# Two transformer layers: linear attention, LoRA feed-forward, top-64 attention, routed experts

A Trainium2 kernel in raw Bass, and a series of changes to it. Each change is traced through the code, then its result is given.

The kernel runs two layers over 2048 tokens: linear attention with a LoRA feed-forward, then top-64 attention over 16 heads with memory keys, followed by a routed expert feed-forward. The top-64 part works in 64 groups of four heads: TensorE fills score banks, ScalarE drains them into the three-deep ring `S`, counts entries above a cut and takes exponents, and VectorE finds the pivot, the 64th-largest value `thr` and the mask `F`. Where the pivot method leaves a row uncertain, `doubt` is set and a `dve.If` recomputes the threshold with eight rounds of `max`, with `match_replace` between them. TensorE then multiplies by the values into `bank[7]`, and VectorE divides and adds the heads into `ACC`. Semaphores, and drains inside that branch, order the work: `link` and `mark` count Vector instructions on `s_dve` against the build-time counter `done[0]`, while `s_cut`, `s_cnt`, `s_lose`, `s_yb` and `s_acc` order work across engines.

## The inputs

The reference program's inputs, by name, type and shape:

~~~text
L0_attn_x: float32 [1, 2048, 128]
L0_attn_W_qkv: float32 [128, 384]
L0_attn_b_qkv: float32 [384]
L0_attn_W_proj: float32 [128, 128]
L0_attn_b_proj: float32 [128]
L0_ffn_wi: float32 [512, 128]
L0_ffn_bi: float32 [512]
L0_ffn_wo: float32 [128, 512]
L0_ffn_bo: float32 [128]
L0_ffn_lora_A: float32 [8, 16, 128]
L0_ffn_lora_B: float32 [8, 512, 16]
L0_ffn_gate_w: float32 [8, 128]
L0_ffn_gate_b: float32 [8]
L1_attn_Wq: float32 [128, 1024]
L1_attn_Wkv: float32 [128, 2048]
L1_attn_Wo: float32 [1024, 128]
L1_attn_bo: float32 [128]
L1_attn_pre_proj: float32 [16, 16]
L1_attn_post_proj: float32 [16, 16]
L1_attn_mem_k: float32 [16, 16, 64]
L1_attn_mem_v: float32 [16, 16, 64]
L1_ffn_ln_w: float32 [128]
L1_ffn_ln_b: float32 [128]
L1_ffn_router_w: float32 [128, 8]
L1_ffn_gate_w: float32 [8, 128, 256]
L1_ffn_up_w: float32 [8, 128, 256]
L1_ffn_down_w: float32 [8, 256, 128]
L1_ffn_sh_gate: float32 [128, 256]
L1_ffn_sh_up: float32 [128, 256]
L1_ffn_sh_down: float32 [256, 128]
~~~

## The kernel

This version passes the check below. Parts that the changes do not touch are left out, as marked.

~~~python
from contextlib import ExitStack
import concourse.bass as bass
from concourse import mybir
ALU = mybir.AluOpType
ACT = mybir.ActivationFunctionType
AX = mybir.AxisListType
F32 = mybir.dt.float32
P = 128
TOK = 2048
NT = TOK // P
E0 = 8
FF = 512
H1, DH, MEM, TOPK = 16, 64, 16, 64
INNER = H1 * DH
UNITS = NT * H1
WIDE = MEM + TOK
FI = 256
EPS = 1e-5
LOW = 2.0 ** -30
FILL = -1.0
NS = 3
SC = 1024
BIG_ = 2.0 ** 90
RANGE = 60000.0
NEAR = 2.0 ** -11
CH = 16
HALF = 2.0 ** 23
CUT = 56
CONSTS = 4 + 2 * E0 + 9
GU = 4
NG = UNITS // GU
F16 = mybir.dt.float16
BF16 = mybir.dt.bfloat16
_INS = ['L0_attn_x', 'L0_attn_W_qkv', 'L0_attn_b_qkv', 'L0_ffn_wi', 'L0_ffn_bi', 'L0_ffn_wo', 'L0_ffn_bo',
        'L0_ffn_lora_A', 'L0_ffn_lora_B', 'L0_ffn_gate_w', 'L0_ffn_gate_b', 'L1_attn_Wq', 'L1_attn_Wkv', 'L1_attn_Wo',
        'L1_attn_bo', 'L1_attn_pre_proj', 'L1_attn_mem_k', 'L1_attn_mem_v', 'L1_ffn_ln_w', 'L1_ffn_ln_b',
        'L1_ffn_router_w', 'L1_ffn_gate_w', 'L1_ffn_up_w', 'L1_ffn_down_w', 'L1_ffn_sh_gate', 'L1_ffn_sh_up',
        'L1_ffn_sh_down']
def wide(t):
    return MEM + P * (t + 1)
def slots(t):
    return -(-P * (t + 1) // SC)
def lists(row, n, c):
    k = n // 64 + (4 * c < n % 64)
    return bass.AP(tensor=row.tensor, offset=row.offset + 4 * c, ap=[list(row.ap[0]), [64, k], [1, 4]])
class Fills:
    def __init__(self):
        self.names, self.engine = [], []
    def add(self, name, engine):
        self.names.append(name)
        self.engine.append(engine)
    def index(self, name):
        return self.names.index(name)
    def drained(self, n):
        return self.engine[:n + 1].count(self.engine[n])
def plan_fills():
    f = Fills()
# ... lines 58 to 94 left out
def plan_slots():
    names = [("q", 0, 0, 0)]
    for k in range(NG):
        names.append(("m", k, 0, 0))
        for i in range(GU):
            if i == GU - 1 and k + 1 < NG:
                names.append(("q", k + 1, 0, 0))
            names += [("s", k, i, c) for c in range(slots(k // 4))]
    return names
def plan_turns():
    names = []
    for k in range(NG):
        names += [("p", k, j) for j in range(k // 4 + 1)]
        names.append(("m", k, 0))
    return names
# ... lines 110 to 116 left out
    def up(n):
        for i in range(2):
            f.add(("g", *divmod(n, 4), i), "act")
            f.add(("u", *divmod(n, 4), i), "dve")
# ... lines 121 to 126 left out
def build(nc, out, x, Wqkv, bqkv, wi, bi, wo, bo0, loraA, loraB, gate_w, gate_b, Wq, Wkv, Wo, bo1, pre, mem_k, mem_v,
          ln_w, ln_b, router_w, gw1, uw1, dw1, shg, shu, shd):
    fills, ffills = plan_fills(), plan_ffn1()
    with ExitStack() as ctx:
        def sb(name, shape, dt=F32):
            return ctx.enter_context(nc.sbuf_tensor(name, shape, dt))
        def sem(name):
            return ctx.enter_context(nc.semaphore(name))
        X = sb("X", [P, NT, P])
        Y = sb("Y", [P, NT, P])
        hT = sb("hT", [P, TOK])
        R = sb("R", [P, (NS * GU + 2) * WIDE])
        WP = sb("WP", [P, 4096])
        G = sb("G", [P, H1, P])
        Mk = sb("Mk", [P, H1 * MEM])
        qT = sb("qT", [P, 2, GU, P])
        M = sb("M", [P, H1, P])
        MV = sb("MV", [2 * GU * MEM, 2, 512])
# ... lines 145 to 185 left out
        SA = R[:, 0:16512]
        BIG = R[:, 16512:16512 + 12288]
        w0 = WP[:, :]
        PT = WP[:, 0:2048].rearrange("p (r c) -> p r c", r=4)
        ACC = WP[:, 2048:4096].rearrange("p (t c) -> p t c", t=NT)
# ... lines 191 to 201 left out
        kvr = BIG[:, 0:NT * 257].rearrange("p (t c) -> p t c", t=NT)
        pqT = BIG[:, 4112:4112 + TOK]
        pickT = BIG[:, 0:2 * TOK].rearrange("p (k c) -> p k c", k=2)
        mid = BIG[:, 4096:4096 + 8192].rearrange("p (r n c) -> p r n c", r=2, n=8)
        T1 = SA[:, 0:2048]
        T2 = SA[:, 2048:4096]
        pick = SA[:, 0:4096].rearrange("p (k t c) -> p k t c", k=2, t=NT)
        wstage = SA[:, 4096:4096 + 1792]
        wi_r = wstage[:, 0:512].rearrange("p (f c) -> p f c", f=4)
        wo_r = wstage[:, 512:1024]
        lB_r = wstage[:, 1024:1536].rearrange("p (f e r) -> p f e r", f=4, e=E0)
        lA_r = wstage[:, 1536:1664]
        gw_r = wstage[0:E0, 1664:1792]
        Wq_r = SA[:, 6144:7168]
        Wk_r = SA[:, 7168:8192]
        mk_r = SA[0:MEM, 8192:9216]
        Wv_r = SA[:, 9216:10240]
        pre_b = SA[:, 10240:10368].rearrange("p (c k) -> p c k", c=8)
        WqT = SA[:, 4096:5120].rearrange("p (c n) -> p c n", c=8)
        WkT = SA[:, 5120:6144].rearrange("p (c n) -> p c n", c=8)
        mkT = SA[:, 10368:10496].rearrange("p (c m) -> p c m", c=8)
        mv_r = SA[0:MEM, 10496:11520]
        WvT = SA[:, 11520:12544].rearrange("p (c n) -> p c n", c=8)
        mvT = SA[:, 12544:12672].rearrange("p (c m) -> p c m", c=8)
        WvZ = SA[:, 13184:15232].rearrange("p (c e n) -> p c e n", c=8, e=2)
        mvZ = SA[:, 15232:16256].rearrange("p (c e m) -> p c e m", c=8, e=2)
        mkS = SA[:, 2048:4096].rearrange("p (c k m) -> p c k m", c=8, k=H1)
        S = R[:, 0:NS * GU * WIDE].rearrange("p (r i n) -> p r i n", r=NS, i=GU)
        A = R[:, NS * GU * WIDE:(NS * GU + 2) * WIDE].rearrange("p (r n) -> p r n", r=2)
        F = sb("F", [P, GU, WIDE], BF16)
        gw_sb = SA[:, 0:2304].rearrange("p (e i) -> p e i", e=E0 + 1)
        uw_sb = SA[:, 2304:4608].rearrange("p (e i) -> p e i", e=E0 + 1)
        dw_sb = SA[:, 4608:6912].rearrange("p (e i d) -> p e i d", e=E0 + 1, i=2)
        N1 = SA[:, 6912:8960].rearrange("p (t c) -> p t c", t=NT)
        xsT = SA[:, 11008:13056]
        lnw = SA[:, 13056:13312].rearrange("p (a c) -> p a c", a=2)
        sg = BIG[:, 0:2048].rearrange("p (r c) -> p r c", r=4)
        hm = BIG[:, 2048:6144].rearrange("p (r i c) -> p r i c", r=4, i=2)
        XS = BIG[:, 6144:8192].rearrange("p (t c) -> p t c", t=NT)
        WkS = BIG[:, 4096:4096 + 8192].rearrange("p (r c k n) -> p r c k n", r=2, c=8, k=4)
        banks = [ctx.enter_context(nc.psum_tensor(f"bank{n}", [P, 2, 512] if n < 4 and n % 2 == 0 else [P, 512], F32))
                 for n in (0, 2, 4, 5, 6, 7)]
        bank = [banks[0][:, 0, :], banks[0][:, 1, :], banks[1][:, 0, :], banks[1][:, 1, :],
                banks[2][:, :], banks[3][:, :], banks[4][:, :], banks[5][:, :]]
        score = [banks[0][:, :, :].rearrange("p a b -> p (a b)"), banks[1][:, :, :].rearrange("p a b -> p (a b)")]
        s_x, s_w0, s_stage, s_wa, s_wf, s_ln = (sem(n) for n in ("s_x", "s_w0", "s_stage", "s_wa", "s_wf", "s_ln"))
        s_const = sem("s_const")
        s_dve = sem("s_dve")
        s_act = sem("s_act")
        s_pool = sem("s_pool")
        s_fill = sem("s_fill")
        s_drain_a = sem("s_drain_a")
        s_drain_v = sem("s_drain_v")
        s_rows = sem("s_rows")
        s_var = sem("s_var")
        s_std = sem("s_std")
        s_phi_in, s_phi = sem("s_phi_in"), sem("s_phi")
        s_pk, s_pq = sem("s_pk"), sem("s_pq")
        s_kvm = sem("s_kvm")
        s_logit, s_exp = sem("s_logit"), sem("s_exp")
        s_pick = sem("s_pick")
        s_pre, s_WkS, s_mkS, s_G = sem("s_pre"), sem("s_WkS"), sem("s_mkS"), sem("s_G")
        s_out = sem("s_out")
        s_wv, s_ones = sem("s_wv"), sem("s_ones")
        s_sfill, s_sdrain = sem("s_sfill"), sem("s_sdrain")
        s_cut = sem("s_cut")
        s_cnt = sem("s_cnt")
        s_eight = sem("s_eight")
        s_lose = sem("s_lose")
        s_prob = sem("s_prob")
        s_pm = sem("s_pm")
        s_tfill, s_tdrain = sem("s_tfill"), sem("s_tdrain")
        s_pv = sem("s_pv")
        s_zs = sem("s_zs")
        s_yb, s_acc = sem("s_yb"), sem("s_acc")
        s_y1 = sem("s_y1")
        s_sig_in, s_sig = sem("s_sig_in"), sem("s_sig")
        s_ffill, s_fdrain_a, s_fdrain_v = (sem(n) for n in ("s_ffill", "s_fdrain_a", "s_fdrain_v"))
        slot_of = {name: n for n, name in enumerate(plan_slots())}
        turn_of = {name: n for n, name in enumerate(plan_turns())}
        def last_slot(k, i):
            return slot_of["s", k, i, slots(k // 4) - 1]
        def turned(k):
            return turn_of["p", k, k // 4] + 1
        def half(k):
            return slice(GU * MEM * (k % 2), GU * MEM * (k % 2) + GU * MEM)
        def blocks_before(k):
            return sum(j // 4 + 1 for j in range(k))
        block = ctx.enter_context(nc.Block())
        @block.sync
        def _(sp):
            sp.dma_start(X[:, :, :], x[0].rearrange("(t p) c -> p t c", p=P)).then_inc(s_x, 16)
            sp.dma_start(Wqkv_sb, Wqkv).then_inc(s_w0, 16)
            sp.dma_start(wi_r, wi.rearrange("(f p) c -> p f c", p=P)).then_inc(s_stage, 16)
            sp.dma_start(wo_r, wo).then_inc(s_stage, 16)
            for f in range(4):
                sp.dma_start(lB_r[:, f], loraB[:, f * P:(f + 1) * P, :].rearrange("e f r -> f e r")).then_inc(s_stage, 16)
            sp.dma_start(lA_r, loraA.rearrange("e r c -> (e r) c")).then_inc(s_stage, 16)
            sp.dma_start(gw_r, gate_w).then_inc(s_stage, 16)
            sp.wait_ge(s_tfill, turned(NG - 1))
            sp.wait_ge(s_pm, NG)
            sp.dma_start(lnw[:, 0, :], ln_w.rearrange("(a n) -> a n", a=1).to_broadcast([P, P])).then_inc(s_ln, 16)
            sp.dma_start(lnw[:, 1, :], ln_b.rearrange("(a n) -> a n", a=1).to_broadcast([P, P])).then_inc(s_ln, 16)
            sp.dma_start(gw_sb[:, 0:E0, :], gw1.rearrange("e c i -> c e i")).then_inc(s_wf, 16)
            sp.dma_start(uw_sb[:, 0:E0, :], uw1.rearrange("e c i -> c e i")).then_inc(s_wf, 16)
# ... lines 307 to 314 left out
        def _(pool):
# ... lines 316 to 324 left out
            pool.memset(full[:, 1:2], 0.0).then_inc(s_pool, 1)
            pool.memset(place[:, 0:1], 0.0).then_inc(s_const, 1)
            for n in range(E0):
                pool.memset(rank8[:, :, n:n + 1], float(E0 - n)).then_inc(s_const, 1)
                pool.memset(place[:, n + 1:n + 2], float(n + 1)).then_inc(s_const, 1)
            pool.wait_ge(s_pool, 7)
            pool.affine_select(out=ident[:, :], in_=ident[:, :], compare_op=ALU.not_equal, fill=1.0, base=0,
                               pattern=[[-1, P]], channel_multiplier=1).then_inc(s_const, 1)
            pool.affine_select(out=cmask, in_=cmask, compare_op=ALU.is_ge, fill=FILL, base=0,
                               pattern=[[-1, P]], channel_multiplier=1).then_inc(s_pool, 1)
            b3 = bdm[:, :].rearrange("p (b m) -> p b m", b=16)
# ... lines 336 to 340 left out
            for n, fill in ((0, 0.0), (1, FILL / 2)):
                pool.affine_select(out=full[:, n:n + 1], in_=full[:, n:n + 1], compare_op=ALU.is_ge, fill=fill,
                                   base=MEM + 1 - TOPK, pattern=[[0, 1]], channel_multiplier=1).then_inc(s_const, 1)
            pool.wait_ge(s_pool, 10)
            pool.wait_ge(s_const, 4 + 2 * E0 + 4)
# ... lines 346 to 350 left out
            pool.tensor_copy(identb[:, :], ident[:, :]).then_inc(s_const, 1)
            pool.tensor_scalar(nidentb[:, :], ident[:, :], -1.0, None, ALU.mult).then_inc(s_const, 1)
        @block.scalar
        def _(act):
            acts = [0]
            def link(ins):
                acts[0] += 1
                ins.then_inc(s_act, 1)
                act.wait_ge(s_act, acts[0])
            def drain(name, dst, func=ACT.Copy, src=lambda b: b, **kw):
                n = fills.index(name)
                act.wait_ge(s_fill, n + 1)
                act.activation(dst, src(bank[n % 8]), func, **kw).then_inc(s_drain_a, 1)
            def sqrt(n):
                act.wait_ge(s_var, n)
                act.activation(std[:, :], mv[:, :, 1], ACT.Sqrt).then_inc(s_std, 1)
# ... lines 367 to 376 left out
            act.dma_start(mv_r.rearrange("m (h d) -> m h d", h=H1), mem_v.rearrange("h m d -> m h d")).then_inc(s_wa, 16)
            act.dma_start(bob[:, :], bo1.rearrange("(a n) -> a n", a=1).to_broadcast([P, P])).then_inc(s_wa, 16)
            act.dma_start(mk_r.rearrange("m (h d) -> m h d", h=H1), mem_k.rearrange("h m d -> m h d")).then_inc(s_wa, 16)
            act.dma_start(Wo_sb, Wo.rearrange("(c p) n -> p c n", p=P)).then_inc(s_wa, 16)
            for j in range(2):
                act.dma_start(pre_b[DH * j:DH * (j + 1)],
                              pre.rearrange("(c j) k -> j c k", j=2)[j:j + 1].to_broadcast([DH, 8, H1])).then_inc(s_wa, 16)
            sqrt(1)
            for b in range(4):
# ... lines 386 to 397 left out
            act.activation(lAT, bank[n % 8][:, 0:P], ACT.Copy)
            act.activation(gwT[:, :], bank[n % 8][:, P:P + E0], ACT.Copy).then_inc(s_drain_a, 1)
            sqrt(3)
            for b in range(4):
# ... lines 402 to 433 left out
            def drain_slot(name):
# ... lines 435 to 441 left out
                elif kind == "m":
                    if k >= NS:
                        act.wait_ge(s_tfill, turned(k - NS))
                        act.wait_ge(s_pm, k - NS + 1)
                    act.activation(S[:, k % NS, :, 0:MEM], src[:, 0:GU * MEM].rearrange("p (i m) -> p i m", i=GU), ACT.Copy)\
                        .then_inc(s_sdrain, 1)
# ... lines 448 to 451 left out
            def drain_scores(k):
                for name in plan_slots():
                    if name[1] == k and name[0] != "q" or name[0] == "q" and name[1] == k + 1:
                        drain_slot(name)
            def count_above(k, i):
                u = GU * k + i
                n = wide(k // 4)
                if u:
                    act.wait_ge(s_cnt, u)
                act.wait_ge(s_cut, k + 1)
                act.activation(A[:, 0, 0:n], S[:, k % NS, i, 0:n], ACT.Sign, bias=cutb[:, k % 2, i:i + 1], scale=BIG_,
                               accum_out=cnt[:, k % 2, i:i + 1]).then_inc(s_cnt, 1)
            def exponent(k, i):
                n = wide(k // 4)
                act.wait_ge(s_lose, GU * k + i + 1)
                row = S[:, k % NS, i, 0:n]
                act.activation(row, row, ACT.Exp, bias=negm[:, k % 2, i:i + 1], scale=1.0 / LOW).then_inc(s_prob, 1)
            def drain_turn(k, j):
                n, b = turn_of["p", k, j], blocks_before(k) + j
                act.wait_ge(s_tfill, n + 1)
                if b >= 4:
                    act.wait_ge(s_pv, b - 3)
                act.activation(PT[:, b % 4, :], bank[4 + n % 2], ACT.Relu).then_inc(s_tdrain, 1)
            def drain_rest(k):
                n = turn_of["m", k, 0]
                act.wait_ge(s_tfill, n + 1)
                if k:
                    act.wait_ge(s_yb, k)
                act.activation(PmT[half(k), :], bank[4 + n % 2][0:GU * MEM, 0:P], ACT.Copy).then_inc(s_tdrain, 1)
                act.wait_ge(s_pv, blocks_before(k + 1))
                act.activation(Zs[:, :], bank[6], ACT.Copy).then_inc(s_zs, 1)
            drain_slot(("q", 0, 0, 0))
            drain_scores(0)
# ... lines 485 to 503 left out
            def fdrain(name, dst, func=ACT.Copy, **kw):
                n = ffills.index(name)
                act.wait_ge(s_ffill, n + 1)
                act.activation(dst, bank[n % 8], func, **kw).then_inc(s_fdrain_a, 1)
            sqrt(6)
            sqrt(7)
# ... lines 510 to 526 left out
        def _(pe):
            def open_fill(name):
                n = fills.index(name)
                if n >= 8:
                    m = n - 8
                    pe.wait_ge(s_drain_a if fills.engine[m] == "act" else s_drain_v, fills.drained(m))
                return bank[n % 8]
            def turn_rows(which, count, src):
                pe.wait_ge(s_rows, count)
                for b in range(4):
                    k = open_fill((which[0], which[1], b))
                    for i in range(4):
                        last = pe.transpose(k[:, P * i:P * i + P], src[:, 4 * b + i, :], ident[:, :])
                    last.then_inc(s_fill, 1)
# ... lines 541 to 604 left out
            def mids(b):
                for n in range(8):
                    k = open_fill(("mid", b, n))
                    f = n % 4
                    pe.matmul(k, wiT[:, P * f:P * f + P], hT[:, 512 * b:512 * b + 512], start=True, stop=False)
                    pe.matmul(k, lBT[:, P * f:P * f + P], pickT[:, n // 4, 512 * b:512 * b + 512], start=False, stop=True)\
                        .then_inc(s_fill, 1)
# ... lines 612 to 670 left out
            def open_slot(name):
                n = slot_of[name]
                if n >= 2:
                    pe.wait_ge(s_sdrain, n - 1)
                return score[n % 2]
            def queries(k):
                t, g = divmod(k, 4)
                to = open_slot(("q", k, 0, 0))
                for i in range(GU):
                    last = pe.matmul(to[:, P * i:P * i + P], G[:, GU * g + i, :], hT[:, P * t:P * t + P], start=True, stop=True)
                last.then_inc(s_sfill, 1)
            def memories(k):
                t, g = divmod(k, 4)
                to = open_slot(("m", k, 0, 0))
                pe.matmul(to[:, 0:GU * MEM], hT[:, P * t:P * t + P], Mk[:, GU * MEM * g:GU * MEM * g + GU * MEM], start=True,
                          stop=True).then_inc(s_sfill, 1)
# ... lines 687 to 714 left out
            def turn_memory(k):
                n = turn_of["m", k, 0]
                pe.wait_ge(s_tdrain, n - 1)
                pe.wait_ge(s_pm, k + 1)
                pe.transpose(bank[4 + n % 2][0:GU * MEM, 0:P], Pm[:, :, :].rearrange("p i m -> p (i m)"), ident[:, :])\
                    .then_inc(s_tfill, 1)
            def product(k, j):
                pe.wait_ge(s_tdrain, turn_of["p", k, j] + 1)
                if j == 0 and k:
                    pe.wait_ge(s_zs, k)
                pe.matmul(bank[6], Y[:, j, :], PT[:, (blocks_before(k) + j) % 4, :], start=(j == 0), stop=(j == k // 4))\
                    .then_inc(s_pv, 1)
            def values(k):
                t = k // 4
                turn(k, 0)
                for j in range(t + 1):
                    if j < t:
                        turn(k, j + 1)
                    else:
                        turn_memory(k)
                    product(k, j)
            def outputs(k):
                g = k % 4
                pe.wait_ge(s_tdrain, turn_of["m", k, 0] + 1)
                if k:
                    pe.wait_ge(s_acc, k)
                pe.matmul(bank[7], PmT[half(k), :], MV[half(k), g // 2, :], start=True, stop=False, skip_group_check=True)
                pe.wait_ge(s_zs, k + 1)
                for i in range(GU):
                    last = pe.matmul(bank[7][:, P * i:P * i + P], Zs[:, P * i:P * i + P], M[:, GU * g + i, :], start=False,
                                     stop=True, skip_group_check=True)
                last.then_inc(s_yb, 1)
            def group_scores(k, between=None):
                memories(k)
                scores(k, 0)
                if between is not None:
                    outputs(between)
                scores(k, 1)
                scores(k, 2)
                if k + 1 < NG:
                    queries(k + 1)
                scores(k, 3)
# ... lines 757 to 766 left out
            def open_ffill(name):
                n = ffills.index(name)
                if n >= 8:
                    m = n - 8
                    pe.wait_ge(s_fdrain_a if ffills.engine[m] == "act" else s_fdrain_v, ffills.drained(m))
                return bank[n % 8]
            pe.wait_ge(s_rows, 4)
# ... lines 774 to 792 left out
            def up(n):
                e, b = divmod(n, 4)
                src = (xsT if e < E0 else hT[:, :])[:, 512 * b:512 * b + 512]
                for i in range(2):
                    for kind, w in (("g", gw_sb), ("u", uw_sb)):
                        k = open_ffill((kind, e, b, i))
                        pe.matmul(k, w[:, e, P * i:P * i + P], src, start=True, stop=True).then_inc(s_ffill, 1)
            def down(n):
                e, b = divmod(n, 4)
                pe.wait_ge(s_fdrain_v, ffills.drained(ffills.index(("u", e, b, 1))))
                k = open_ffill(("d", e, b))
                for i in range(4):
                    for c in range(2):
                        last = pe.matmul(k[:, P * i:P * i + P], hm[:, n % 4, c, P * i:P * i + P], dw_sb[:, e, c, :],
                                         start=(c == 0), stop=(c == 1))
                last.then_inc(s_ffill, 1)
# ... lines 809 to 814 left out
        def _(dve):
            done = [0]
            def mark(ins):
                done[0] += 1
                ins.then_inc(s_dve, 1)
            def link(ins):
                mark(ins)
                dve.wait_ge(s_dve, done[0])
            norms = [0]
            def normalize(src, dst):
                norms[0] += 1
                for t in range(NT):
                    mark(dve.bn_stats(st6[:, t, :], src[:, t, :]))
                dve.wait_ge(s_dve, done[0])
                for t in range(NT):
                    mark(dve.bn_aggr(mv[:, t, :], st6[:, t, :]))
                dve.wait_ge(s_dve, done[0])
                dve.tensor_scalar(mv[:, :, 1], mv[:, :, 1], EPS, None, ALU.add).then_inc(s_var, 1)
                dve.wait_ge(s_std, norms[0])
                link(dve.reciprocal(rstd[:, :], std[:, :]))
                for t in range(NT):
                    mark(dve.tensor_scalar(dst[:, t, :], src[:, t, :], mv[:, t, 0:1], rstd[:, t:t + 1],
                                           ALU.subtract, ALU.mult))
                dve.wait_ge(s_dve, done[0])
            def drained(name):
                n = fills.index(name)
                dve.wait_ge(s_fill, n + 1)
                return bank[n % 8]
            def bc(ap, n):
                return ap.unsqueeze(len(ap.shape)).to_broadcast(list(ap.shape) + [n])
            T1r = T1.rearrange("p (t c) -> p t c", t=NT)
# ... lines 846 to 848 left out
            for b in range(4):
                k = drained(("q", b))
                dve.tensor_scalar(pqT[:, 512 * b:512 * b + 512], k, bcol[:, 0:1], None, ALU.add).then_inc(s_drain_v, 1)
            keys = kvr[:, :, 0:P]
            dve.wait_ge(s_drain_a, fills.drained(fills.index(("kv", 7))))
            dve.tensor_scalar(T1r, keys, 0.0, None, ALU.min).then_inc(s_phi_in, 1)
            dve.wait_ge(s_drain_v, 4)
            dve.tensor_scalar(T2, pqT, 0.0, None, ALU.min).then_inc(s_phi_in, 1)
            dve.wait_ge(s_phi, 1)
            dve.scalar_tensor_tensor(out=keys, in0=keys, scalar=0.0, in1=T1r, op0=ALU.max, op1=ALU.add).then_inc(s_pk, 1)
            dve.wait_ge(s_phi, 2)
            dve.scalar_tensor_tensor(out=pqT, in0=pqT, scalar=0.0, in1=T2, op0=ALU.max, op1=ALU.add).then_inc(s_pq, 1)
            k = drained("kvsum")
            dve.wait_ge(s_const, CONSTS)
            mark(dve.tensor_tensor(kvm[:, 0:P], k[:, 0:P], bdm[:, :], ALU.mult))
            dve.tensor_copy(ksum, k[:, P:P + 1]).then_inc(s_drain_v, 1)
            dve.wait_ge(s_drain_v, 5)
            dve.wait_ge(s_dve, done[0])
            dve.tensor_scalar(kvm[:, P:P + 16], bdm[:, :].rearrange("p (b m) -> p b m", b=16)[:, :, 0], ksum, None,
                              ALU.mult).then_inc(s_kvm, 1)
            for b in range(8):
                k = drained(("att", b)).rearrange("p (t c) -> p t c", t=2)
# ... lines 871 to 885 left out
            link(dve.tensor_reduce(sm[:, 0, :], L, AX.X, ALU.max))
            dve.tensor_tensor(L, L, bc(sm[:, 0, :], E0), ALU.subtract).then_inc(s_logit, 1)
            dve.wait_ge(s_exp, 1)
            link(dve.tensor_reduce(sm[:, 1, :], L, AX.X, ALU.add))
            dve.wait_ge(s_const, CONSTS)
            def first_max(values, best, onehot):
                link(dve.tensor_reduce(best, values, AX.X, ALU.max))
                link(dve.tensor_tensor(tmp, values, bc(best, E0), ALU.is_equal))
                link(dve.tensor_tensor(tmp, tmp, rank8[:, :, :], ALU.mult))
                link(dve.tensor_reduce(sm[:, 7, :], tmp, AX.X, ALU.max))
                link(dve.tensor_tensor(onehot, tmp, bc(sm[:, 7, :], E0), ALU.is_equal))
# ... lines 897 to 902 left out
            for n in range(2):
                for b in range(4):
# ... lines 905 to 909 left out
                    else:
                        mark(ins)
                dve.wait_ge(s_dve, done[0])
                if n:
                    dve.wait_ge(s_drain_v, fills.drained(fills.index(("lowrank", 3))))
                dve.sem_inc(s_pick, 1)
            for b in range(4):
# ... lines 917 to 923 left out
                if b == 1:
                    dve.wait_ge(s_wa, 16 * 9)
                    link(dve.tensor_scalar(pre_b, pre_b, DH ** -0.5 * LOW, None, ALU.mult))
            dve.wait_ge(s_dve, done[0])
            dve.wait_ge(s_drain_v, fills.drained(fills.index(("ffn0", 3))))
            dve.wait_ge(s_drain_a, fills.drained(fills.index("memk")))
# ... lines 930 to 942 left out
            mark(dve.tensor_copy(sm[:, 5, 0:8], Wo_sb[:, :, P - 1]))
            mark(dve.tensor_copy(sm[:, 6, 0:1], bob[:, P - 1:P]))
            mark(dve.memset(WvZ, 0.0))
            link(dve.memset(mvZ, 0.0))
            for e in range(2):
                own = slice(DH * e, DH * e + DH)
                mark(dve.tensor_tensor(WvZ[own, :, e, :], WvT[own], bc(sm[own, 4, 0:8], P), ALU.subtract))
                for j in range(2):
                    m0 = MEM * (2 * j + e)
                    mark(dve.tensor_copy(mvZ[own, j::2, e, m0:m0 + MEM], mvT[own, j::2, :]))
            mark(dve.tensor_tensor(Wo_sb, Wo_sb, bc(sm[:, 5, 0:8], P), ALU.subtract))
            link(dve.tensor_scalar(bob[:, :], bob[:, :], sm[:, 6, 0:1], None, ALU.subtract))
            dve.sem_inc(s_wv, 1)
            dve.wait_ge(s_WkS, 4)
# ... lines 957 to 963 left out
            dve.wait_ge(s_fill, fills.index(("MV", 3)) + 1)
            link(dve.memset(ACC[:, :, P - 1:P], 0.0))
            link(dve.memset(doubts[:, :, :], 0.0))
            def chunks(k, i):
                n = wide(k // 4)
                dve.wait_ge(s_sdrain, last_slot(k, i) + 1)
                for c in range(CH):
                    mark(dve.max(cand[:, :, c, i], lists(S[:, k % NS, i, 0:n], n, c)))
            def pivots(k):
                dve.wait_ge(s_dve, done[0])
                mark(dve.tensor_reduce(top[:, :], cand[:, 0].rearrange("p l u -> p u l"), AX.X, ALU.max))
                link(dve.tensor_scalar(W16[:, 0, :], cand[:, :, :, :].rearrange("p r l u -> p (r l u)"), 1.0 / LOW, -RANGE,
                                       ALU.mult, ALU.max))
                flip, runs = 0, 8
                while runs < TOPK:
                    inner = 8 * CH * GU // (2 * runs)
                    src = W16[:, flip, :].rearrange("p (r h n) -> p r h n", r=runs, h=2)
                    flip = 1 - flip
                    dst = W16[:, flip, :].rearrange("p (h r n) -> p h r n", h=2, r=runs)
                    mark(dve.tensor_tensor(dst[:, 0], src[:, :, 0, :], src[:, ::-1, 1, :], ALU.max))
                    link(dve.tensor_tensor(dst[:, 1], src[:, :, 0, :], src[:, ::-1, 1, :], ALU.min))
                    d = runs // 2
                    while d:
                        src = W16[:, flip, :].rearrange("p (r h n) -> p r h n", h=2, n=d * inner)
                        flip = 1 - flip
                        dst = W16[:, flip, :].rearrange("p (r h n) -> p r h n", h=2, n=d * inner)
                        mark(dve.tensor_tensor(dst[:, :, 0, :], src[:, :, 0, :], src[:, :, 1, :], ALU.max))
                        link(dve.tensor_tensor(dst[:, :, 1, :], src[:, :, 0, :], src[:, :, 1, :], ALU.min))
                        d //= 2
                    runs *= 2
                src = W16[:, flip, :].rearrange("p (r h u) -> p r h u", h=2, u=GU)
                dst = W16[:, 1 - flip, 0:CUT * GU].rearrange("p (r u) -> p r u", u=GU)
                link(dve.tensor_tensor(dst, src[:, 0:CUT, 0, :], src[:, CUT - 1::-1, 1, :], ALU.max))
                link(dve.tensor_reduce(piv[:, :], dst.rearrange("p r u -> p u r"), AX.X, ALU.min))
                mark(dve.tensor_scalar(negm[:, k % 2, :], top[:, :], -1.0 / LOW, None, ALU.mult))
                link(dve.tensor_scalar(cutt[:, :], piv[:, :], -BIG_ * LOW * (1 - NEAR), None, ALU.mult))
                link(dve.scalar_tensor_tensor(out=cutb[:, k % 2, :], in0=piv[:, :], scalar=-BIG_ * LOW * (1 + NEAR),
                                              in1=cutt[:, :], op0=ALU.mult, op1=ALU.max))
                dve.sem_inc(s_cut, 1)
            def below(k, i):
                u, n = GU * k + i, wide(k // 4)
                row = S[:, k % NS, i, 0:n]
                if i == 0:
                    link(dve.tensor_scalar(r9[:, :, 0], cutb[:, k % 2, :], -1.0 / BIG_, None, ALU.mult))
                link(dve.scalar_tensor_tensor(out=A[:, 1, 0:n], in0=row, scalar=r9[:, i, 0:1], in1=row, op0=ALU.is_gt,
                                              op1=ALU.subtract, reverse1=True))
                dve.max(r9[:, i, 1:9], A[:, 1, 0:n]).then_inc(s_eight, 1)
                dve.wait_ge(s_eight, u + 1)
            def threshold(k):
                t = k // 4
                n = wide(t)
                th = thr[:, :]
                dve.wait_ge(s_cnt, GU * k + GU)
                dve.wait_ge(s_eight, GU * k + GU)
                link(dve.tensor_scalar(idx[:, :], cnt[:, k % 2, :], -0.5, TOPK - n / 2 + 0.25, ALU.mult, ALU.add))
                mark(dve.scalar_tensor_tensor(out=tie[:, :], in0=r9[:, :, 1], scalar=-BIG_, in1=cutb[:, k % 2, :],
                                              op0=ALU.mult, op1=ALU.is_le))
                link(dve.tensor_scalar(idx[:, :], idx[:, :], HALF, -HALF, ALU.add, ALU.add))
                link(dve.tensor_tensor(hit[:, :, :], place[:, :].unsqueeze(1).to_broadcast([P, GU, 9]), bc(idx[:, :], 9),
                                       ALU.is_equal))
                link(dve.tensor_tensor(hit[:, :, :], hit[:, :, :], r9[:, :, :], ALU.mult))
                link(dve.tensor_reduce(th, hit[:, :, :], AX.X, ALU.add))
                if t == 0:
                    link(dve.tensor_scalar(th, th, full[:, 0:1], full[:, 1:2], ALU.mult, ALU.add))
                for g in range(4):
                    rows_g = slice(32 * g, 32 * g + 32)
                    mark(dve.scalar_tensor_tensor(out=doubt[:, GU * g:GU * g + GU], in0=th[rows_g, :], scalar=0.0,
                                                  in1=tie[rows_g, :], op0=ALU.is_equal, op1=ALU.max))
                dve.wait_ge(s_dve, done[0])
                link(dve.tensor_reduce(doubts[:, 0, 0:1], doubt[:, :], AX.X, ALU.max))
                link(dve.transpose(doubts[:, 1, :], doubts[:, 0, :]))
                link(dve.tensor_reduce(flag[:, :], doubts[0:1, 1, :], AX.X, ALU.max))
                doubtful = dve.value_load(flag[0:1, 0:1], min_val=0, max_val=1)
                with dve.If(doubtful != 0):
                    for i in range(GU):
                        s_, a_, m_ = S[:, k % NS, i, 0:n], A[:, 1, 0:n], r9[:, i, 1:9]
                        for r in range(8):
                            dve.max(m_, a_ if r else s_)
                            dve.drain()
                            if r < 7:
                                dve.match_replace(a_, m_, a_ if r else s_, 2 * FILL)
                                dve.drain()
                        dve.tensor_copy(thr[:, i:i + 1], m_[:, 7:8])
                        dve.drain()
                for i in range(GU):
                    if i == 0 and k:
                        dve.wait_ge(s_tfill, turned(k - 1))
                    dve.tensor_scalar(F[:, i, 0:n], S[:, k % NS, i, 0:n], thr[:, i:i + 1], 4.0, ALU.is_lt, ALU.mult)\
                        .then_inc(s_lose, 1)
            def memory_weights(k):
                dve.wait_ge(s_prob, GU * k + GU)
                if k:
                    dve.wait_ge(s_tfill, turn_of["m", k - 1, 0] + 1)
                dve.scalar_tensor_tensor(out=Pm[:, :, :], in0=F[:, :, 0:MEM], scalar=1.0, in1=S[:, k % NS, :, 0:MEM],
                                         op0=ALU.is_lt, op1=ALU.mult).then_inc(s_pm, 1)
            def gather_heads(k):
                t, g = divmod(k, 4)
                dve.wait_ge(s_yb, k + 1)
                link(dve.reciprocal(rden[:, :], bank[7].rearrange("p (i c) -> p i c", i=GU)[:, :, P - 1]))
                y = ACC[:, t, 0:P - 1]
                for i in range(GU):
                    ins = dve.scalar_tensor_tensor(out=y, in0=bank[7][:, P * i:P * i + P - 1], scalar=rden[:, i:i + 1],
                                                   in1=bob[:, 0:P - 1] if g == 0 and i == 0 else y, op0=ALU.mult,
                                                   op1=ALU.add)
                    link(ins)
                dve.sem_inc(s_acc, 1)
            for i in range(GU):
                chunks(0, i)
            for p in range(NG + 2):
                if p < NG:
                    pivots(p)
# ... lines 1075 to 1084 left out
                if p < NG:
                    for i in range(GU):
                        below(p, i)
                    threshold(p)
            normalize(ACC, N1)
            link(dve.tensor_tensor(X[:, :, :], X[:, :, :], N1, ALU.add))
            normalize(X, Y)
            normalize(Y, N1)
            dve.wait_ge(s_ln, 48)
            link(dve.tensor_tensor(N1, N1, lnw[:, 0, :].unsqueeze(1).to_broadcast([P, NT, P]), ALU.mult))
            dve.tensor_tensor(N1, N1, lnw[:, 1, :].unsqueeze(1).to_broadcast([P, NT, P]), ALU.add).then_inc(s_rows, 1)
            n = ffills.index("logit1")
            dve.wait_ge(s_ffill, n + 1)
            dve.tensor_copy(L.rearrange("p t e -> p (t e)"), bank[n % 8][:, 0:NT * E0]).then_inc(s_fdrain_v, 1)
            dve.wait_ge(s_fdrain_v, 1)
            first_max(L, sm[:, 4, :], oh1)
            dve.sem_inc(s_sig_in, 1)
            dve.wait_ge(s_sig, 1)
            dve.tensor_tensor(XS, N1, bc(sm[:, 5, :], P), ALU.mult).then_inc(s_rows, 1)
            def ff(name):
                n = ffills.index(name)
                dve.wait_ge(s_ffill, n + 1)
                return bank[n % 8]
            def hidden(n):
                e, b = divmod(n, 4)
                if n >= 4:
                    dve.wait_ge(s_ffill, ffills.index(("d", *divmod(n - 4, 4))) + 1)
                for i in range(2):
                    dve.wait_ge(s_fdrain_a, ffills.drained(ffills.index(("g", e, b, i))))
                    dve.tensor_tensor(hm[:, n % 4, i, :], sg[:, (2 * n + i) % 4, :], ff(("u", e, b, i)), ALU.mult)\
                        .then_inc(s_fdrain_v, 1)
# ... lines 1116 to 1132 left out
            for n in range(4 * (E0 + 1)):
                if n + 1 < 4 * (E0 + 1):
                    hidden(n + 1)
                gather(n)
            dve.wait_ge(s_dve, done[0])
            dve.wait_ge(s_fdrain_v, ffills.engine.count("dve"))
            normalize(Y, N1)
            dve.tensor_tensor(X[:, :, :], X[:, :, :], N1, ALU.add).then_inc(s_y1, 1)
def kernel(**inputs):
# ... lines 1142 to 1146 left out
    for name in _INS:
        a = np.ascontiguousarray(inputs[name])
        arrays[f"in_{name}"] = a
        args.append(nc.dram_tensor(f"in_{name}", a.shape, mybir.dt.from_np(a.dtype), kind="ExternalInput").ap())
    out = nc.dram_tensor("out", (1, TOK, P), F32, kind="ExternalOutput").ap()
# ... lines 1152 to 1154 left out
~~~

## The check

Each version is built for the chip and then run in the instruction-level simulator with its race detector on. The run must end, and the outputs must be finite and agree with the reference within bounds. A version can fail by a data race (a PSUM bank conflict among them), a semaphore race, a deadlock, NaN or inf, wrong values, a read of memory that it has not written, or a refusal by the build. The simulator fills memory that was never written with NaN and refuses most reads of bytes that still belong to an earlier tile.

## Change 1, to the kernel above

This one passes the check and is taken as given; some later changes start from it.

~~~diff
--- before.py
+++ after.py
@@ -23,6 +23,7 @@
 BIG_ = 2.0 ** 90
 RANGE = 60000.0
 NEAR = 2.0 ** -11
+SLACK = 2.0 ** -14
 CH = 16
 HALF = 2.0 ** 23
 CUT = 56
@@ -1009,6 +1010,23 @@
                                               op1=ALU.subtract, reverse1=True))
                 dve.max(r9[:, i, 1:9], A[:, 1, 0:n]).then_inc(s_eight, 1)
                 dve.wait_ge(s_eight, u + 1)
+            def settle(k, i):
+                n = wide(k // 4)
+                dve.tensor_reduce(doubts[:, 0, 0:1], doubt[:, i::GU], AX.X, ALU.max)
+                dve.drain()
+                dve.transpose(doubts[:, 1, :], doubts[:, 0, :])
+                dve.drain()
+                link(dve.tensor_reduce(flag[:, :], doubts[0:1, 1, :], AX.X, ALU.max))
+                row, rest, m_ = S[:, k % NS, i, 0:n], A[:, 1, 0:n], r9[:, i, 1:9]
+                with dve.If(dve.value_load(flag[0:1, 0:1], min_val=0, max_val=1) != 0):
+                    for r in range(8):
+                        dve.max(m_, rest if r else row)
+                        dve.drain()
+                        if r < 7:
+                            dve.match_replace(rest, m_, rest if r else row, 2 * FILL)
+                            dve.drain()
+                    dve.tensor_copy(thr[:, i:i + 1], m_[:, 7:8])
+                    dve.drain()
             def threshold(k):
                 t = k // 4
                 n = wide(t)
~~~

## Change 2, on top of change 1

This one passes the check and is taken as given; some later changes start from it.

~~~diff
--- before.py
+++ after.py
@@ -23,7 +23,6 @@
 BIG_ = 2.0 ** 90
 RANGE = 60000.0
 NEAR = 2.0 ** -11
-SLACK = 2.0 ** -14
 CH = 16
 HALF = 2.0 ** 23
 CUT = 56
@@ -1016,7 +1015,8 @@
                 dve.drain()
                 dve.transpose(doubts[:, 1, :], doubts[:, 0, :])
                 dve.drain()
-                link(dve.tensor_reduce(flag[:, :], doubts[0:1, 1, :], AX.X, ALU.max))
+                dve.tensor_reduce(flag[:, :], doubts[0:1, 1, :], AX.X, ALU.max)
+                dve.drain()
                 row, rest, m_ = S[:, k % NS, i, 0:n], A[:, 1, 0:n], r9[:, i, 1:9]
                 with dve.If(dve.value_load(flag[0:1, 0:1], min_val=0, max_val=1) != 0):
                     for r in range(8):
~~~

## Change 3, on top of change 1

~~~diff
--- before.py
+++ after.py
@@ -997,7 +997,8 @@
                 link(dve.tensor_tensor(dst, src[:, 0:CUT, 0, :], src[:, CUT - 1::-1, 1, :], ALU.max))
                 link(dve.tensor_reduce(piv[:, :], dst.rearrange("p r u -> p u r"), AX.X, ALU.min))
                 mark(dve.tensor_scalar(negm[:, k % 2, :], top[:, :], -1.0 / LOW, None, ALU.mult))
-                link(dve.tensor_scalar(cutt[:, :], piv[:, :], -BIG_ * LOW * (1 - NEAR), None, ALU.mult))
+                link(dve.tensor_scalar(cutt[:, :], piv[:, :], -BIG_ * LOW * (1 - NEAR), BIG_ * LOW * SLACK,
+                                       ALU.mult, ALU.add))
                 link(dve.scalar_tensor_tensor(out=cutb[:, k % 2, :], in0=piv[:, :], scalar=-BIG_ * LOW * (1 + NEAR),
                                               in1=cutt[:, :], op0=ALU.mult, op1=ALU.max))
                 dve.sem_inc(s_cut, 1)
@@ -1054,15 +1055,7 @@
                 doubtful = dve.value_load(flag[0:1, 0:1], min_val=0, max_val=1)
                 with dve.If(doubtful != 0):
                     for i in range(GU):
-                        s_, a_, m_ = S[:, k % NS, i, 0:n], A[:, 1, 0:n], r9[:, i, 1:9]
-                        for r in range(8):
-                            dve.max(m_, a_ if r else s_)
-                            dve.drain()
-                            if r < 7:
-                                dve.match_replace(a_, m_, a_ if r else s_, 2 * FILL)
-                                dve.drain()
-                        dve.tensor_copy(thr[:, i:i + 1], m_[:, 7:8])
-                        dve.drain()
+                        settle(k, i)
                 for i in range(GU):
                     if i == 0 and k:
                         dve.wait_ge(s_tfill, turned(k - 1))
~~~

This change adds `BIG_ * LOW * SLACK` to `cutt` and replaces the inline recomputation in `threshold` with calls of `settle(k, i)` under `dve.If(doubtful != 0)`. Two things are to be checked: whether the shifted `cutb` still yields the exact `TOPK`-th value or a set `doubt`, and whether `s_dve` reaches the count in `done[0]` on both paths of that `dve.If`.

The cut `-cutb / BIG_` is `LOW` times the smaller of `piv * (1 + NEAR)` and `piv * (1 - NEAR) - SLACK`. `idx` is 64 minus the count above that cut. Outside 0 to 8 no entry of `place` matches, `th` is 0, and `ALU.is_equal` sets `doubt`; an entry equal to the cut sets `tie`. At `t == 0` the first 47 rows, which hold fewer than 64 valid entries, take `FILL / 2` through `full` instead. So the shifted cut is covered.

`link` calls `mark`, which runs `done[0] += 1` while the kernel is built, whereas `s_dve` rises only when the instruction executes. The four `settle(k, i)` calls hold one `link` each inside `with dve.If(doubtful != 0):`. A taken branch gives 4 counted and 4 raised; a skipped branch gives 4 counted and 0 raised.

With group 0 free of doubt, the four `F` writes follow, and trip 1 opens `pivots(1)` with `dve.wait_ge(s_dve, done[0])`, which is 4 short. Only Vector instructions raise `s_dve`, and the rest stand behind this wait. The `dve.sem_inc(s_cut, 1)` of `pivots(1)` is never reached, `s_cut` stays at 1, and `count_above(1, 0)` waits for 2 on ScalarE: both engines are parked for good.

Verdict: it deadlocks.

Result: the version deadlocked.

~~~text
DeadlockException: Deadlock detected!
simulate(): machine quiescent with 29 timeline(s) still parked — deadlock:
  core 0 I-16270: parked on SemWait { wait: SyncWait { sync_type: semaphore, id: 107, ant_name: Some("s_dve"), wait_mode: sem_ge_imm, wait_value: Some(528), wait_reg: None }, receive_overhead_ns: 7 }
  core 0 I-16271: parked on DeviceAcquire { device: Engine { engine: DVE, component: WAIT_STAGE }, role: OTHER, parts: DeviceParts { mask: 65535, mode: 0 } }
  core 0 I-16273: parked on DeviceAcquire { device: Engine { engine: DVE, component: WAIT_STAGE }, role: OTHER, parts: DeviceParts { mask: 65535, mode: 0 } }
  core 0 I-16274: parked on DeviceAcquire { device: Engine { engine: DVE, component: WAIT_STAGE }, role: OTHER, parts: DeviceParts { mask: 65535, mode: 0 } }
[cut]
~~~

## Change 4, on top of change 2

~~~diff
--- before.py
+++ after.py
@@ -23,6 +23,7 @@
 BIG_ = 2.0 ** 90
 RANGE = 60000.0
 NEAR = 2.0 ** -11
+SLACK = 2.0 ** -14
 CH = 16
 HALF = 2.0 ** 23
 CUT = 56
@@ -996,7 +997,8 @@
                 link(dve.tensor_tensor(dst, src[:, 0:CUT, 0, :], src[:, CUT - 1::-1, 1, :], ALU.max))
                 link(dve.tensor_reduce(piv[:, :], dst.rearrange("p r u -> p u r"), AX.X, ALU.min))
                 mark(dve.tensor_scalar(negm[:, k % 2, :], top[:, :], -1.0 / LOW, None, ALU.mult))
-                link(dve.tensor_scalar(cutt[:, :], piv[:, :], -BIG_ * LOW * (1 - NEAR), None, ALU.mult))
+                link(dve.tensor_scalar(cutt[:, :], piv[:, :], -BIG_ * LOW * (1 - NEAR), BIG_ * LOW * SLACK,
+                                       ALU.mult, ALU.add))
                 link(dve.scalar_tensor_tensor(out=cutb[:, k % 2, :], in0=piv[:, :], scalar=-BIG_ * LOW * (1 + NEAR),
                                               in1=cutt[:, :], op0=ALU.mult, op1=ALU.max))
                 dve.sem_inc(s_cut, 1)
@@ -1054,15 +1056,7 @@
                 doubtful = dve.value_load(flag[0:1, 0:1], min_val=0, max_val=1)
                 with dve.If(doubtful != 0):
                     for i in range(GU):
-                        s_, a_, m_ = S[:, k % NS, i, 0:n], A[:, 1, 0:n], r9[:, i, 1:9]
-                        for r in range(8):
-                            dve.max(m_, a_ if r else s_)
-                            dve.drain()
-                            if r < 7:
-                                dve.match_replace(a_, m_, a_ if r else s_, 2 * FILL)
-                                dve.drain()
-                        dve.tensor_copy(thr[:, i:i + 1], m_[:, 7:8])
-                        dve.drain()
+                        settle(k, i)
                 for i in range(GU):
                     if i == 0 and k:
                         dve.wait_ge(s_tfill, turned(k - 1))
~~~

This change adds `BIG_ * LOW * SLACK` to `cutt` and has `threshold` call the drain-ordered `settle(k, i)` for each unit under `dve.If(doubtful != 0)`. Two things are to be checked: whether the writes of `doubts` and `flag` in `settle` are complete before each read, the nested `value_load` included, and whether the shifted `cutb` still yields the exact `TOPK`-th value or a set `doubt`.

Inside `settle` the reduce into `doubts[:, 0, 0:1]`, the transpose into `doubts[:, 1, :]` and the reduce into `flag` are each followed by `dve.drain()`, and only then comes the nested `value_load`. The Trainium skill's "PSUM — Partial Sum Buffer" states that a drain waits for the engine to go fully idle, so each write has landed before its reader. In the inner branch every `max`, every `match_replace` and the copy into `thr` has its own drain, so the later `F` writes read a finished `thr`. `settle` contains no `mark` or `link`, so `done[0]` and `s_dve` agree on both paths of both branches.

The added term is 2^90 * 2^-30 * 2^-14 = 2^46, which lowers the cut by at most 2^-14 in score units. `count_above` and `below` both take their cut from the same `cutb`. `idx` is 64 minus the count: 0 to 8 picks exactly one column of `r9`. Any other value leaves `th` at 0, which sets `doubt`, as does an entry equal to the cut through `tie`; at `t == 0` the first 47 rows, which hold fewer than 64 valid entries, take `FILL / 2` through `full` instead. A doubted unit gets eight rounds of eight, so `m_[:, 7:8]` is the 64th value.

Verdict: it passes the check.

Result: the version passed the check.

## Change 5, on top of change 2

~~~diff
--- before.py
+++ after.py
@@ -23,6 +23,7 @@
 BIG_ = 2.0 ** 90
 RANGE = 60000.0
 NEAR = 2.0 ** -11
+SLACK = 2.0 ** -14
 CH = 16
 HALF = 2.0 ** 23
 CUT = 56
@@ -1054,15 +1055,7 @@
                 doubtful = dve.value_load(flag[0:1, 0:1], min_val=0, max_val=1)
                 with dve.If(doubtful != 0):
                     for i in range(GU):
-                        s_, a_, m_ = S[:, k % NS, i, 0:n], A[:, 1, 0:n], r9[:, i, 1:9]
-                        for r in range(8):
-                            dve.max(m_, a_ if r else s_)
-                            dve.drain()
-                            if r < 7:
-                                dve.match_replace(a_, m_, a_ if r else s_, 2 * FILL)
-                                dve.drain()
-                        dve.tensor_copy(thr[:, i:i + 1], m_[:, 7:8])
-                        dve.drain()
+                        settle(k, i)
                 for i in range(GU):
                     if i == 0 and k:
                         dve.wait_ge(s_tfill, turned(k - 1))
~~~

This change defines the constant `SLACK`, which no printed line reads, and replaces the inline recomputation under `dve.If(doubtful != 0)` with calls of the drain-ordered `settle(k, i)`. Two things are to be checked: whether `doubt[:, i::GU]` selects every row group's mark for unit `i`, and whether `flag` is complete before the nested `value_load` with `s_dve` matching `done[0]` on every path.

The loop `for g in range(4)` writes columns `GU * g` to `GU * g + 3` of `doubt`, so column 4g + i carries unit i for partitions 32g to 32g + 31. `doubt[:, i::GU]` takes columns i, i + 4, i + 8 and i + 12, which is all 128 rows of unit i. Their maximum lands in column 0 of `doubts[:, 0, :]`, the transpose lays it along row 0 of `doubts[:, 1, :]`, and the last reduce gives one `flag`. A unit with `flag` 0 has no `tie` and no `th` of 0 in any row, so its `thr` already stands. A unit with `flag` 1 gets seven removals of eight and an eighth `max`, hence the 64th value.

The reduce into `flag` is followed by `dve.drain()` before the nested `value_load`, and a drain completes only when the engine is idle, so the load sees the finished value. `settle` issues no `mark` or `link`: `done[0]` grows by 0 when it is built and `s_dve` by 0 when it runs. The next `dve.wait_ge(s_dve, done[0])` in `pivots` is met whichever branches were taken.

Verdict: it passes the check.

Result: the version passed the check.

## Change 6, to the kernel above

~~~diff
--- before.py
+++ after.py
@@ -23,6 +23,7 @@
 BIG_ = 2.0 ** 90
 RANGE = 60000.0
 NEAR = 2.0 ** -11
+SLACK = 2.0 ** -14
 CH = 16
 HALF = 2.0 ** 23
 CUT = 56
@@ -996,7 +997,8 @@
                 link(dve.tensor_tensor(dst, src[:, 0:CUT, 0, :], src[:, CUT - 1::-1, 1, :], ALU.max))
                 link(dve.tensor_reduce(piv[:, :], dst.rearrange("p r u -> p u r"), AX.X, ALU.min))
                 mark(dve.tensor_scalar(negm[:, k % 2, :], top[:, :], -1.0 / LOW, None, ALU.mult))
-                link(dve.tensor_scalar(cutt[:, :], piv[:, :], -BIG_ * LOW * (1 - NEAR), None, ALU.mult))
+                link(dve.tensor_scalar(cutt[:, :], piv[:, :], -BIG_ * LOW * (1 - NEAR), BIG_ * LOW * SLACK,
+                                       ALU.mult, ALU.add))
                 link(dve.scalar_tensor_tensor(out=cutb[:, k % 2, :], in0=piv[:, :], scalar=-BIG_ * LOW * (1 + NEAR),
                                               in1=cutt[:, :], op0=ALU.mult, op1=ALU.max))
                 dve.sem_inc(s_cut, 1)
~~~

This change defines `SLACK` and adds `BIG_ * LOW * SLACK` to `cutt`, one of the two values whose maximum becomes `cutb`. Two things are to be checked: whether the added term has the scale and sign that `cutb` needs as the bias of `count_above` and the cut of `below`, and whether `threshold` still selects the `TOPK`-th value from `r9` or sets `doubt`.

`BIG_ * LOW * SLACK` is 2^90 * 2^-30 * 2^-14 = 2^46, the same scale as the `piv` products, which carry `BIG_ * LOW`. `count_above` takes the sign of `BIG_` times the score plus `cutb`, and `below` uses `cutb` times `-1.0 / BIG_`, an exact power of two, so both compare with the same cut. That cut is `LOW` times the smaller of `piv * (1 + NEAR)` and `piv * (1 - NEAR) - SLACK`. A positive term in `cutt` can therefore only lower it, and it stays below `piv` for either sign. `link` on `cutt` still precedes its reader.

A lower cut can only raise the count above it. `idx` becomes 64 minus that count. At 0 the cut itself, `r9[:, :, 0]`, separates exactly 64 entries; at 1 to 8 the matching column is the 64th value. At any other value no `place` entry matches, `th` is 0, and `ALU.is_equal` sets `doubt`; an entry equal to the cut sets it through `tie`. At `t == 0` the first 47 rows, which hold fewer than 64 valid entries, take `FILL / 2` through `full` instead. The branch then runs eight rounds of eight and copies `m_[:, 7:8]`, the 64th value, into `thr`, so every row keeps the right set.

Verdict: it passes the check.

Result: the version passed the check.
